# Scalar-engine issue order of row doubling, operand copies and kernel splits in the raw-Bass DLRM tower

A Trainium2 kernel in raw Bass, reviewed for correctness before it was run.

## The reference

~~~python
import numpy as np
import jax
import jax.numpy as jnp
def _softmax(x, axis=-1):
    return jax.nn.softmax(x, axis=axis)
def _gelu(x):
    return jax.nn.gelu(x, approximate=True)
def _silu(x):
    return jax.nn.silu(x)
def _sigmoid(x):
    return jax.nn.sigmoid(x)
def _layernorm(x, axis=-1, eps=1e-05):
    m = jnp.mean(x, axis=axis, keepdims=True)
    v = jnp.var(x, axis=axis, keepdims=True)
    return (x - m) / jnp.sqrt(v + eps)
def _scatter_add(tgt, idx, src, axis=0):
    return tgt.at[idx].add(src)
def _segment_sum(src, seg, n):
    return jax.ops.segment_sum(src, seg, n)
kernel_name = 'mk_dlrm_tower_d1_rec_r8_18a944'
def setup_inputs(seed: int=0):
    np.random.seed(seed)
    _w = jnp.asarray
    def _rec_inputs():
        import jax
        import jax.numpy as jnp
        _tk = jax.random.key(seed)
        dense_ctx = jax.random.normal(jax.random.fold_in(_tk, 190), (512, 16), jnp.float32)
        ids = jnp.stack([jax.random.randint(jax.random.fold_in(_tk, 200 + f), (512,), 0, v, jnp.int32) for f, v in enumerate([1250, 12500, 1250, 1250, 1000, 1250, 12500, 1000, 1000, 12500, 12500, 125000, 125000, 125000, 12500, 1250, 1000, 1250, 1250, 1250, 12500, 12500, 1250, 1250, 1250, 1000, 1250, 1250, 1250, 1000, 1250, 1000])], axis=1)
        tbl_0 = 0.05 * jax.random.normal(jax.random.fold_in(_tk, 500 + 0), (1250, 64), jnp.float32)
        tbl_1 = 0.05 * jax.random.normal(jax.random.fold_in(_tk, 500 + 1), (12500, 64), jnp.float32)
        tbl_2 = 0.05 * jax.random.normal(jax.random.fold_in(_tk, 500 + 2), (1250, 64), jnp.float32)
        tbl_3 = 0.05 * jax.random.normal(jax.random.fold_in(_tk, 500 + 3), (1250, 64), jnp.float32)
        tbl_4 = 0.05 * jax.random.normal(jax.random.fold_in(_tk, 500 + 4), (1000, 64), jnp.float32)
        tbl_5 = 0.05 * jax.random.normal(jax.random.fold_in(_tk, 500 + 5), (1250, 64), jnp.float32)
        tbl_6 = 0.05 * jax.random.normal(jax.random.fold_in(_tk, 500 + 6), (12500, 64), jnp.float32)
        tbl_7 = 0.05 * jax.random.normal(jax.random.fold_in(_tk, 500 + 7), (1000, 64), jnp.float32)
        tbl_8 = 0.05 * jax.random.normal(jax.random.fold_in(_tk, 500 + 8), (1000, 64), jnp.float32)
        tbl_9 = 0.05 * jax.random.normal(jax.random.fold_in(_tk, 500 + 9), (12500, 64), jnp.float32)
        tbl_10 = 0.05 * jax.random.normal(jax.random.fold_in(_tk, 500 + 10), (12500, 64), jnp.float32)
        tbl_11 = 0.05 * jax.random.normal(jax.random.fold_in(_tk, 500 + 11), (125000, 64), jnp.float32)
        tbl_12 = 0.05 * jax.random.normal(jax.random.fold_in(_tk, 500 + 12), (125000, 64), jnp.float32)
        tbl_13 = 0.05 * jax.random.normal(jax.random.fold_in(_tk, 500 + 13), (125000, 64), jnp.float32)
        tbl_14 = 0.05 * jax.random.normal(jax.random.fold_in(_tk, 500 + 14), (12500, 64), jnp.float32)
        tbl_15 = 0.05 * jax.random.normal(jax.random.fold_in(_tk, 500 + 15), (1250, 64), jnp.float32)
        tbl_16 = 0.05 * jax.random.normal(jax.random.fold_in(_tk, 500 + 16), (1000, 64), jnp.float32)
        tbl_17 = 0.05 * jax.random.normal(jax.random.fold_in(_tk, 500 + 17), (1250, 64), jnp.float32)
        tbl_18 = 0.05 * jax.random.normal(jax.random.fold_in(_tk, 500 + 18), (1250, 64), jnp.float32)
        tbl_19 = 0.05 * jax.random.normal(jax.random.fold_in(_tk, 500 + 19), (1250, 64), jnp.float32)
        tbl_20 = 0.05 * jax.random.normal(jax.random.fold_in(_tk, 500 + 20), (12500, 64), jnp.float32)
        tbl_21 = 0.05 * jax.random.normal(jax.random.fold_in(_tk, 500 + 21), (12500, 64), jnp.float32)
        tbl_22 = 0.05 * jax.random.normal(jax.random.fold_in(_tk, 500 + 22), (1250, 64), jnp.float32)
        tbl_23 = 0.05 * jax.random.normal(jax.random.fold_in(_tk, 500 + 23), (1250, 64), jnp.float32)
        tbl_24 = 0.05 * jax.random.normal(jax.random.fold_in(_tk, 500 + 24), (1250, 64), jnp.float32)
        tbl_25 = 0.05 * jax.random.normal(jax.random.fold_in(_tk, 500 + 25), (1000, 64), jnp.float32)
        tbl_26 = 0.05 * jax.random.normal(jax.random.fold_in(_tk, 500 + 26), (1250, 64), jnp.float32)
        tbl_27 = 0.05 * jax.random.normal(jax.random.fold_in(_tk, 500 + 27), (1250, 64), jnp.float32)
        tbl_28 = 0.05 * jax.random.normal(jax.random.fold_in(_tk, 500 + 28), (1250, 64), jnp.float32)
        tbl_29 = 0.05 * jax.random.normal(jax.random.fold_in(_tk, 500 + 29), (1000, 64), jnp.float32)
        tbl_30 = 0.05 * jax.random.normal(jax.random.fold_in(_tk, 500 + 30), (1250, 64), jnp.float32)
        tbl_31 = 0.05 * jax.random.normal(jax.random.fold_in(_tk, 500 + 31), (1000, 64), jnp.float32)
        _rk = jax.random.fold_in(_tk, 7)
        W_top1 = 0.0441942 * jax.random.normal(jax.random.fold_in(_tk, 801), (512, 512), jnp.float32)
        W_top2 = 0.0441942 * jax.random.normal(jax.random.fold_in(_tk, 802), (512, 256), jnp.float32)
        W_top3 = 0.0625 * jax.random.normal(jax.random.fold_in(_tk, 803), (256, 1), jnp.float32)
        b_top1 = jnp.zeros((512,), jnp.float32)
        b_top2 = jnp.zeros((256,), jnp.float32)
        return (dense_ctx, ids, tbl_0, tbl_1, tbl_2, tbl_3, tbl_4, tbl_5, tbl_6, tbl_7, tbl_8, tbl_9, tbl_10, tbl_11, tbl_12, tbl_13, tbl_14, tbl_15, tbl_16, tbl_17, tbl_18, tbl_19, tbl_20, tbl_21, tbl_22, tbl_23, tbl_24, tbl_25, tbl_26, tbl_27, tbl_28, tbl_29, tbl_30, tbl_31, W_top1, b_top1, W_top2, b_top2, W_top3)
    dense_ctx, ids, tbl_0, tbl_1, tbl_2, tbl_3, tbl_4, tbl_5, tbl_6, tbl_7, tbl_8, tbl_9, tbl_10, tbl_11, tbl_12, tbl_13, tbl_14, tbl_15, tbl_16, tbl_17, tbl_18, tbl_19, tbl_20, tbl_21, tbl_22, tbl_23, tbl_24, tbl_25, tbl_26, tbl_27, tbl_28, tbl_29, tbl_30, tbl_31, W_top1, b_top1, W_top2, b_top2, W_top3 = _rec_inputs()
    def _L0_rec_setup():
        import jax, jax.numpy as jnp
        import numpy as np
        BATCH = 1024
        NUM_FIELDS = 32
        EMBED_DIM = 64
        NUM_IX = NUM_FIELDS * (NUM_FIELDS - 1) // 2
        key = jax.random.key(seed)
        kx, kk = jax.random.split(key)
        x = jax.random.normal(kx, (BATCH, NUM_FIELDS, EMBED_DIM), dtype=jnp.float32)
        fan = EMBED_DIM + EMBED_DIM
        limit = float(np.sqrt(6.0 / fan))
        kernel = jax.random.uniform(kk, (EMBED_DIM, NUM_IX, EMBED_DIM), dtype=jnp.float32, minval=-limit, maxval=limit)
        return {'x': x, 'kernel': kernel}
    _L0_rec_all = _L0_rec_setup()
    _L0_rec_in = {k: v for k, v in _L0_rec_all.items() if k in ('kernel',)}
    del _L0_rec_all
    return {'dense_ctx': dense_ctx, 'ids': ids, 'tbl_0': tbl_0, 'tbl_1': tbl_1, 'tbl_2': tbl_2, 'tbl_3': tbl_3, 'tbl_4': tbl_4, 'tbl_5': tbl_5, 'tbl_6': tbl_6, 'tbl_7': tbl_7, 'tbl_8': tbl_8, 'tbl_9': tbl_9, 'tbl_10': tbl_10, 'tbl_11': tbl_11, 'tbl_12': tbl_12, 'tbl_13': tbl_13, 'tbl_14': tbl_14, 'tbl_15': tbl_15, 'tbl_16': tbl_16, 'tbl_17': tbl_17, 'tbl_18': tbl_18, 'tbl_19': tbl_19, 'tbl_20': tbl_20, 'tbl_21': tbl_21, 'tbl_22': tbl_22, 'tbl_23': tbl_23, 'tbl_24': tbl_24, 'tbl_25': tbl_25, 'tbl_26': tbl_26, 'tbl_27': tbl_27, 'tbl_28': tbl_28, 'tbl_29': tbl_29, 'tbl_30': tbl_30, 'tbl_31': tbl_31, 'W_top1': W_top1, 'b_top1': b_top1, 'W_top2': W_top2, 'b_top2': b_top2, 'W_top3': W_top3, 'L0_rec_kernel': _L0_rec_in['kernel']}
def reference(dense_ctx, ids, tbl_0, tbl_1, tbl_2, tbl_3, tbl_4, tbl_5, tbl_6, tbl_7, tbl_8, tbl_9, tbl_10, tbl_11, tbl_12, tbl_13, tbl_14, tbl_15, tbl_16, tbl_17, tbl_18, tbl_19, tbl_20, tbl_21, tbl_22, tbl_23, tbl_24, tbl_25, tbl_26, tbl_27, tbl_28, tbl_29, tbl_30, tbl_31, W_top1, b_top1, W_top2, b_top2, W_top3, L0_rec_kernel):
    import jax
    import jax.numpy as jnp
    def _L0_rec_ref(x, kernel):
        import jax, jax.numpy as jnp
        import numpy as np
        BATCH = 1024
        NUM_FIELDS = 32
        EMBED_DIM = 64
        NUM_IX = NUM_FIELDS * (NUM_FIELDS - 1) // 2
        num_fields = x.shape[1]
        row, col = np.triu_indices(num_fields, k=1)
        p = x[:, row]
        q = x[:, col]
        out = jnp.einsum('bni,oni,bno->bn', p, kernel, q)
        return out
    e = jnp.stack([tbl_0[ids[:, 0]], tbl_1[ids[:, 1]], tbl_2[ids[:, 2]], tbl_3[ids[:, 3]], tbl_4[ids[:, 4]], tbl_5[ids[:, 5]], tbl_6[ids[:, 6]], tbl_7[ids[:, 7]], tbl_8[ids[:, 8]], tbl_9[ids[:, 9]], tbl_10[ids[:, 10]], tbl_11[ids[:, 11]], tbl_12[ids[:, 12]], tbl_13[ids[:, 13]], tbl_14[ids[:, 14]], tbl_15[ids[:, 15]], tbl_16[ids[:, 16]], tbl_17[ids[:, 17]], tbl_18[ids[:, 18]], tbl_19[ids[:, 19]], tbl_20[ids[:, 20]], tbl_21[ids[:, 21]], tbl_22[ids[:, 22]], tbl_23[ids[:, 23]], tbl_24[ids[:, 24]], tbl_25[ids[:, 25]], tbl_26[ids[:, 26]], tbl_27[ids[:, 27]], tbl_28[ids[:, 28]], tbl_29[ids[:, 29]], tbl_30[ids[:, 30]], tbl_31[ids[:, 31]]], axis=1)
    z = _L0_rec_ref(e, L0_rec_kernel)
    z = z.reshape(z.shape[0], -1)
    h = jnp.concatenate([z, dense_ctx], axis=1)
    h = jnp.maximum(h @ W_top1 + b_top1, 0.0)
    h = jnp.maximum(h @ W_top2 + b_top2, 0.0)
    y = h @ W_top3
    return y
_drawn_inputs = setup_inputs
def setup_inputs(seed=0):
    import zlib
    import numpy as np
    out = dict(_drawn_inputs(seed))
    spreads = {'b_top1': (0.0, 0.1), 'b_top2': (0.0, 0.1)}
    factors = {}
    for name, (base, spread) in spreads.items():
        noise = np.random.default_rng([zlib.crc32(name.encode()), seed]).standard_normal(out[name].shape)
        drawn = base * np.exp(spread * noise) if base else spread * noise
        out[name] = jnp.asarray(drawn.astype(out[name].dtype))
    for name, factor in factors.items():
        out[name] = (out[name] * factor).astype(out[name].dtype)
    return out
~~~

## The kernel before

This version deadlocked:

~~~text
DeadlockException: Deadlock detected!
simulate(): machine quiescent with 19 timeline(s) still parked — deadlock:
  core 0 I-1520: parked on DeviceAcquire { device: Engine { engine: PE, component: WAIT_STAGE }, role: OTHER, parts: DeviceParts { mask: 65535, mode: 0 } }
  core 0 I-1520: parked on SemWait { wait: SyncWait { sync_type: semaphore, id: 140, ant_name: Some("doubled"), wait_mode: sem_ge_imm, wait_value: Some(7), wait_reg: None }, receive_overhead_ns: 29 }
  core 0 I-1521: parked on DeviceAcquire { device: Engine { engine: PE, component: WAIT_STAGE }, role: OTHER, parts: DeviceParts { mask: 65535, mode: 0 } }
  core 0 I-1522: parked on DeviceAcquire { device: Engine { engine: PE, component: WAIT_STAGE }, role: OTHER, parts: DeviceParts { mask: 65535, mode: 0 } }
  core 0 I-1523: parked on DeviceAcquire { device: Engine { engine: PE, component: WAIT_STAGE }, role: OTHER, parts: DeviceParts { mask: 65535, mode: 0 } }
  core 0 I-1525: parked on DeviceAcquire { device: Engine { engine: PE, component: WAIT_STAGE }, role: OTHER, parts: DeviceParts { mask: 65535, mode: 0 } }
  core 0 I-367: parked on SemWait { wait: SyncWait { sync_type: semaphore, id: 140, ant_name: Some("doubled"), wait_mode: sem_ge_imm, wait_value: Some(7), wait_reg: None }, receive_overhead_ns: 8 }
  core 0 I-633: parked on SemWait { wait: SyncWait { sync_type: semaphore, id: 141, ant_name: Some("transposed"), wait_mode: sem_ge_imm, wait_value: Some(7), wait_reg: None }, receive_overhead_ns: 8 }
[cut]
~~~

~~~python
from contextlib import ExitStack
import numpy as np
import concourse.bass as bass
from concourse import mybir
from concourse.alu_op_type import AluOpType as ALU
F32, F32R, I32 = mybir.dt.float32, mybir.dt.float32r, mybir.dt.int32
ACT = mybir.ActivationFunctionType
P = 128
BATCH, FIELDS, EMBED = 512, 32, 64
DENSE, HID1, HID2 = 16, 512, 256
NB = BATCH // P
GROUPS = FIELDS // 2
PSUM_BANKS, BANK = 8, 512
BLOCKS = [(j, pair) for j in range(1, FIELDS) for pair in range((j + 1) // 2)]
NBLOCKS = len(BLOCKS)
UNIT = 2
UNITS = [(j, pair, min(UNIT, (j + 1) // 2 - pair)) for j in range(1, FIELDS)
         for pair in range(0, (j + 1) // 2, UNIT)]
NUNITS = len(UNITS)
FIRST_BLOCK = [sum(u[2] for u in UNITS[:k]) for k in range(NUNITS + 1)]
UNITS_THROUGH = [sum(u[0] <= j for u in UNITS) for j in range(FIELDS)]
CHUNK = 64
CHUNKS = NBLOCKS // CHUNK
STRIPS = 4
SEL_W = 62
K_GROUP = 16
K_GROUPS = NBLOCKS // K_GROUP
K_STAGES = 3
K_RING = 8
ROW_RING = 16
M_RING = 4
T_RING = 3
COPY_RING = 2
P_RING = 7
LAG = 3
LO_LAG = 1
LEAD = 3
EARLY = 5
def unit_of_block(t):
    return next(k for k in range(NUNITS) if FIRST_BLOCK[k + 1] > t)
OPERANDS_AFTER, LO_AFTER = {-1: [0, 1]}, {-1: [0, 1]}
_lo_at = -1
for _f in range(2, FIELDS):
    _last = UNITS_THROUGH[_f - 1] - 1
    _at = _last if _f <= EARLY else max(_last - LEAD, _lo_at)
    OPERANDS_AFTER.setdefault(_at, []).append(_f)
    _lo_at = min(_at + LO_LAG, _last)
    LO_AFTER.setdefault(_lo_at, []).append(_f)
SPLIT_AFTER = {-1: [0, 1]}
for _g in range(2, K_GROUPS):
    _at = UNITS_THROUGH[_g - 1] - 1 if _g < K_RING else unit_of_block(K_GROUP * (_g - K_RING + 1) + 8)
    SPLIT_AFTER.setdefault(_at, []).append(_g)
GATHERED = 22
def on_pool(k):
    return UNITS[k][0] >= GATHERED and k % 4 == 3
def pool_units(k):
    return sum(on_pool(i) for i in range(k + 1))
def dve_units(k):
    return k + 1 - pool_units(k)
def tower(nc, ids, tables, kernel_t, consts, w1, dense_t, b1, w2, b2, w3, y):
    ctx = ExitStack()
    with ctx:
        def sb(name, shape, dt=F32):
            return ctx.enter_context(nc.sbuf_tensor(name, shape, dt))
        def ps(name, shape):
            return ctx.enter_context(nc.psum_tensor(name, shape, F32))
        def sem(name):
            return ctx.enter_context(nc.semaphore(name))
        idx = sb("idx", [P, FIELDS * NB], I32)
        rows = sb("rows", [P, ROW_RING, NB, EMBED])
        const = sb("const", [P, P + SEL_W])
        identity, selector = const[:, 0:P], const[:, P:P + SEL_W]
        rows_twice = sb("rows_twice", [P, 2, NB, 2, EMBED])
        e_pair = sb("e_pair", [P, GROUPS, BATCH])
        e_hi = sb("e_hi", [P, M_RING, BATCH], F32R)
        e_lo = sb("e_lo", [P, M_RING, BATCH], F32R)
        k_stage = sb("k_stage", [P, K_STAGES, K_GROUP // 2, P])
        k_split = sb("k_split", [P, K_RING * K_GROUP // 2, 2, P], F32R)
        t_copy = sb("t_copy", [P, COPY_RING, UNIT * BATCH])
        prod = sb("prod", [P, P_RING, UNIT * BATCH])
        z_sb = sb("z_sb", [P, CHUNKS, BATCH])
        dense_sb = sb("dense_sb", [P, BATCH])
        w1_sb = sb("w1_sb", [P, CHUNKS + 1, HID1])
        w2_sb = sb("w2_sb", [P, HID1 // P, HID2])
        w3_sb = sb("w3_sb", [P, HID2 // P])
        b1_sb = sb("b1_sb", [P, HID1 // P])
        b2_sb = sb("b2_sb", [P, HID2 // P])
        h1_sb = rows[:, 0:8].rearrange("p (m f) t e -> p m (f t e)", m=4)
        h2_sb = rows[:, 8:12].rearrange("p (m f) t e -> p m (f t e)", m=2)
        y_sb = rows[0:1, 12:14].rearrange("p f t e -> p (f t e)")
        t_ps = ps("t_ps", [P, T_RING * UNIT, BANK])
        tr_ps = ps("tr_ps", [P, NB, P])
        z_ps = ps("z_ps", [P, BANK])
        ids_arrived = sem("ids_arrived")
        const_arrived = sem("const_arrived")
        weights_arrived = sem("weights_arrived")
        rows_arrived = [sem(f"rows_arrived_{f}") for f in range(FIELDS)]
        k_arrived = [sem(f"k_arrived_{s}") for s in range(K_STAGES)]
        k_hi_done = sem("k_hi_done")
        k_lo_done = sem("k_lo_done")
        doubled = sem("doubled")
        transposed = sem("transposed")
        e_hi_done = sem("e_hi_done")
        e_pair_done = sem("e_pair_done")
        e_lo_done = sem("e_lo_done")
        t_done = sem("t_done")
        t_copied = sem("t_copied")
        prod_done = sem("prod_done")
        pool_prod_done = sem("pool_prod_done")
        summed = sem("summed")
        z_done = sem("z_done")
        h1_ready, h1_act = sem("h1_ready"), sem("h1_act")
        h2_ready, h2_act = sem("h2_ready"), sem("h2_act")
        y_ready, y_done, y_stored = sem("y_ready"), sem("y_done"), sem("y_stored")
        block = ctx.enter_context(nc.Block())
        def halves(g):
            ring = (g % K_RING) * (K_GROUP // 2)
            at = slice(ring, ring + K_GROUP // 2)
            return g % K_STAGES, at, ((slice(0, 64), slice(64, 128), 0), (slice(64, 128), slice(0, 64), 1))
        def wait_for_sum(engine, k):
            if k >= P_RING:
                engine.wait_ge(summed, -(-FIRST_BLOCK[k - P_RING + 1] // STRIPS))
        def freed_units(g):
            return unit_of_block(K_GROUP * (g - K_RING + 1) - 1) + 1
        @block.sync
        def _(sp):
            sp.dma_start(idx[:], ids).then_inc(ids_arrived, 16)
            sp.dma_start(const[:], consts).then_inc(const_arrived, 16)
            for g in range(K_GROUPS):
                if g >= K_STAGES:
                    sp.wait_ge(k_lo_done, 2 * (g - K_STAGES + 1))
                n = K_GROUP // 2
                sp.dma_start(k_stage[:, g % K_STAGES], kernel_t[:, g * n:(g + 1) * n, :]).then_inc(
                    k_arrived[g % K_STAGES], 16)
                if g == K_STAGES:
                    for dst, src in ((w1_sb, w1), (w2_sb, w2), (w3_sb, w3), (b1_sb, b1), (b2_sb, b2),
                                     (dense_sb, dense_t)):
                        sp.dma_start(dst[:], src).then_inc(weights_arrived, 16)
            sp.wait_ge(y_done, 1)
            sp.dma_start(y, y_sb).then_inc(y_stored, 16)
            sp.wait_ge(y_stored, 16)
        @block.gpsimd
        def _(pool):
            pool.wait_ge(ids_arrived, 16)
            for f in range(FIELDS):
                if f >= ROW_RING:
                    pool.wait_ge(doubled, f - ROW_RING + 1)
                for t in range(NB):
                    at = f * NB + t
                    nc.gpsimd.indirect_dma_start(
                        out=rows[:, f % ROW_RING, t, :], out_offset=None, in_=tables[f],
                        in_offset=bass.IndirectOffsetOnAxis(ap=idx[:, at:at + 1], axis=0),
                    ).then_inc(rows_arrived[f], 16)
            for f in range(FIELDS):
                pool.wait_ge(rows_arrived[f], 16 * NB)
            for k in range(NUNITS):
                if on_pool(k):
                    j, pair, n = UNITS[k]
                    pool.wait_ge(t_copied, pool_units(k))
                    wait_for_sum(pool, k)
                    nc.gpsimd.tensor_tensor(
                        prod[:, k % P_RING, 0:n * BATCH], t_copy[:, pool_units(k) % COPY_RING, 0:n * BATCH],
                        e_pair[:, pair:pair + n, :].rearrange("p n b -> p (n b)"), ALU.mult).then_inc(
                            pool_prod_done, 1)
        @block.scalar
        def _(act):
            def double(f):
                act.wait_ge(rows_arrived[f], 16 * NB)
                if f >= 2:
                    act.wait_ge(transposed, f - 1)
                nc.scalar.copy(rows_twice[:, f % 2],
                               rows[:, f % ROW_RING].unsqueeze(2).broadcast_to([P, NB, 2, EMBED])).then_inc(doubled, 1)
            def operands(f):
                act.wait_ge(transposed, f + 1)
                half = slice(64 * (f % 2), 64 * (f % 2) + 64)
                nc.scalar.copy(e_pair[half, f // 2, :], tr_ps[half].rearrange("p t b -> p (t b)")).then_inc(
                    e_pair_done, 1)
                if f >= 1:
                    if f > M_RING:
                        act.wait_ge(t_done, UNITS_THROUGH[f - M_RING])
                    nc.scalar.copy(e_hi[:, f % M_RING, :], tr_ps[:].rearrange("p t b -> p (t b)")).then_inc(
                        e_hi_done, 1)
            def split(g):
                stage, at, parts = halves(g)
                act.wait_ge(k_arrived[stage], 16 * (g // K_STAGES + 1))
                if g >= K_RING:
                    act.wait_ge(t_done, freed_units(g))
                for here, _, col in parts:
                    nc.scalar.copy(k_split[here, at, col, :], k_stage[here, stage]).then_inc(k_hi_done, 1)
            double(0)
            double(1)
            for k in range(-1, NUNITS):
                if k >= 0 and on_pool(k):
                    n = UNITS[k][2]
                    bank = UNIT * (k % T_RING)
                    act.wait_ge(t_done, k + 1)
                    if pool_units(k) > COPY_RING:
                        act.wait_ge(pool_prod_done, pool_units(k) - COPY_RING)
                    nc.scalar.copy(t_copy[:, pool_units(k) % COPY_RING, 0:n * BATCH],
                                   t_ps[:, bank:bank + n, :].rearrange("p n b -> p (n b)")).then_inc(t_copied, 1)
                for f in OPERANDS_AFTER.get(k, ()):
                    operands(f)
                for g in SPLIT_AFTER.get(k, ()):
                    split(g)
                for f in OPERANDS_AFTER.get(k, ()):
                    if 0 < f < FIELDS - 1:
                        double(f + 1)
                done = FIRST_BLOCK[max(k - LAG, 0)] // CHUNK
                before = FIRST_BLOCK[max(k - 1 - LAG, 0)] // CHUNK
                for c in range(before, done):
                    act.wait_ge(summed, (c + 1) * CHUNK // STRIPS)
                    nc.scalar.copy(z_sb[:, c, :], z_ps[:]).then_inc(z_done, 1)
            act.wait_ge(summed, NBLOCKS // STRIPS)
            nc.scalar.copy(z_sb[:, CHUNKS - 1, :], z_ps[:]).then_inc(z_done, 1)
            act.wait_ge(weights_arrived, 16 * 6)
            for m in range(0, HID1 // P, 2):
                act.wait_ge(h1_ready, m + 1)
                nc.scalar.activation(h1_sb[:, m, :], t_ps[:, m, :], ACT.Relu, bias=b1_sb[:, m:m + 1]).then_inc(
                    h1_act, 1)
            act.wait_ge(h2_ready, 1)
            nc.scalar.activation(h2_sb[:, 0, :], t_ps[:, 4, :], ACT.Relu, bias=b2_sb[:, 0:1]).then_inc(h2_act, 1)
            act.wait_ge(y_ready, 1)
            nc.scalar.copy(y_sb, z_ps[0:1, :]).then_inc(y_done, 1)
        @block.vector
        def _(dve):
            def operands(f):
                if f >= 1:
                    dve.wait_ge(e_hi_done, f)
                    nc.vector.tensor_tensor(
                        e_lo[:, f % M_RING, :], tr_ps[:].rearrange("p t b -> p (t b)"),
                        e_hi[:, f % M_RING, :].bitcast(F32), ALU.subtract).then_inc(e_lo_done, 1)
            def split(g):
                stage, at, parts = halves(g)
                for n, (here, there, col) in enumerate(parts):
                    dve.wait_ge(k_hi_done, 2 * g + n + 1)
                    nc.vector.tensor_tensor(k_split[there, at, col, :], k_stage[here, stage],
                                            k_split[here, at, col, :].bitcast(F32),
                                            ALU.subtract).then_inc(k_lo_done, 1)
            for k in range(-1, NUNITS):
                if k >= 0 and not on_pool(k):
                    j, pair, n = UNITS[k]
                    if pair + n == (j + 1) // 2 or pair == 0:
                        dve.wait_ge(e_pair_done, min(2 * (pair + n), j + 1))
                    wait_for_sum(dve, k)
                    dve.wait_ge(t_done, k + 1)
                    bank = UNIT * (k % T_RING)
                    nc.vector.tensor_tensor(
                        prod[:, k % P_RING, 0:n * BATCH], t_ps[:, bank:bank + n, :].rearrange("p n b -> p (n b)"),
                        e_pair[:, pair:pair + n, :].rearrange("p n b -> p (n b)"), ALU.mult).then_inc(prod_done, 1)
                for f in LO_AFTER.get(k, ()):
                    operands(f)
                for g in SPLIT_AFTER.get(k, ()):
                    split(g)
            dve.wait_ge(weights_arrived, 16 * 6)
            for m in range(1, HID1 // P, 2):
                dve.wait_ge(h1_ready, m + 1)
                nc.vector.tensor_scalar(h1_sb[:, m, :], t_ps[:, m, :], b1_sb[:, m:m + 1], 0.0, ALU.add,
                                        ALU.max).then_inc(h1_act, 1)
            dve.wait_ge(h2_ready, 2)
            nc.vector.tensor_scalar(h2_sb[:, 1, :], t_ps[:, 5, :], b2_sb[:, 1:2], 0.0, ALU.add,
                                    ALU.max).then_inc(h2_act, 1)
        @block.tensor
        def _(pe):
            def transpose(f):
                if f >= 1:
                    pe.wait_ge(e_pair_done, f)
                if f >= 2:
                    pe.wait_ge(e_lo_done, f - 1)
                pe.wait_ge(doubled, f + 1)
                for t in range(NB):
                    last = nc.tensor.transpose(tr_ps[:, t, :], rows_twice[:, f % 2, t].rearrange("p h e -> p (h e)"),
                                               identity)
                last.then_inc(transposed, 1)
            def sum_up(first):
                chunk, within = divmod(first, CHUNK)
                if chunk and not within:
                    pe.wait_ge(z_done, chunk)
                last_unit = unit_of_block(first + STRIPS - 1)
                pe.wait_ge(prod_done, dve_units(last_unit))
                if pool_units(last_unit):
                    pe.wait_ge(pool_prod_done, pool_units(last_unit))
                r = within // STRIPS
                for s in range(STRIPS):
                    k = unit_of_block(first + s)
                    col = (first + s - FIRST_BLOCK[k]) * BATCH
                    last = nc.tensor.matmul(
                        z_ps[32 * s:32 * s + 32, :], selector[:, SEL_W - 32 - 2 * r:SEL_W - 2 * r],
                        prod[:, k % P_RING, col:col + BATCH], start=(within == 0),
                        stop=(within == CHUNK - STRIPS))
                last.then_inc(summed, 1)
            pe.wait_ge(const_arrived, 16)
            sums = 0
            for k in range(-1, NUNITS):
                if k >= 0:
                    j, pair, n = UNITS[k]
                    if pair == 0:
                        pe.wait_ge(e_lo_done, j)
                    if k >= T_RING:
                        if on_pool(k - T_RING):
                            pe.wait_ge(t_copied, pool_units(k - T_RING))
                        else:
                            pe.wait_ge(prod_done, dve_units(k - T_RING))
                    for i in range(n):
                        t = FIRST_BLOCK[k] + i
                        if t % K_GROUP == 0:
                            pe.wait_ge(k_lo_done, 2 * (t // K_GROUP + 1))
                        tile = k_split[:, t // 2 % (K_RING * K_GROUP // 2), t % 2, :]
                        bank = t_ps[:, UNIT * (k % T_RING) + i, :]
                        nc.tensor.matmul(bank, tile, e_hi[:, j % M_RING, :], start=True, stop=False)
                        last = nc.tensor.matmul(bank, tile, e_lo[:, j % M_RING, :], start=False, stop=True)
                    last.then_inc(t_done, 1)
                for f in OPERANDS_AFTER.get(k, ()):
                    transpose(f)
                while sums + STRIPS <= FIRST_BLOCK[max(k - LAG + 1, 0)]:
                    sum_up(sums)
                    sums += STRIPS
            while sums < NBLOCKS:
                sum_up(sums)
                sums += STRIPS
            pe.wait_ge(weights_arrived, 16 * 6)
            pe.wait_ge(z_done, CHUNKS)
            for m in range(HID1 // P):
                cols = slice(m * P, (m + 1) * P)
                nc.tensor.matmul(t_ps[:, m, :], w1_sb[:, CHUNKS, cols], dense_sb[:], start=True, stop=False)
                for c in range(CHUNKS):
                    last = nc.tensor.matmul(t_ps[:, m, :], w1_sb[:, c, cols], z_sb[:, c, :], start=False,
                                            stop=(c == CHUNKS - 1))
                last.then_inc(h1_ready, 1)
            pe.wait_ge(h1_act, HID1 // P)
            for m in range(HID2 // P):
                for c in range(HID1 // P):
                    last = nc.tensor.matmul(t_ps[:, 4 + m, :], w2_sb[:, c, m * P:(m + 1) * P], h1_sb[:, c, :],
                                            start=(c == 0), stop=(c == HID1 // P - 1))
                last.then_inc(h2_ready, 1)
            pe.wait_ge(h2_act, HID2 // P)
            for c in range(HID2 // P):
                last = nc.tensor.matmul(z_ps[0:1, :], w3_sb[:, c:c + 1], h2_sb[:, c, :], start=(c == 0),
                                        stop=(c == HID2 // P - 1))
            last.then_inc(y_ready, 1)
def kernel(**inputs):
    import concourse.bacc as bacc
    from concourse.bass_utils import run_bass_kernel_spmd
    pair_index = {}
    for i in range(FIELDS):
        for j in range(i + 1, FIELDS):
            pair_index[i, j] = len(pair_index)
    ids = np.asarray(inputs["ids"]).reshape(NB, P, FIELDS).transpose(1, 2, 0).reshape(P, FIELDS * NB)
    k_in = np.asarray(inputs["L0_rec_kernel"])
    w1_in = np.asarray(inputs["W_top1"])
    k_t = np.zeros((P, NBLOCKS // 2, 2, EMBED), k_in.dtype)
    w1 = np.zeros((CHUNKS + 1, P, HID1), w1_in.dtype)
    for t, (j, pair) in enumerate(BLOCKS):
        for h in range(2):
            i = 2 * pair + h
            if i < j:
                n = pair_index[i, j]
                k_t[64 * (t % 2):64 * (t % 2) + 64, t // 2, h, :] = k_in[:, n, :]
                within = t % CHUNK
                w1[t // CHUNK, 32 * (within % STRIPS) + 2 * (within // STRIPS) + h] = w1_in[n]
    w1[CHUNKS, 0:DENSE] = w1_in[len(pair_index):]
    dense_in = np.asarray(inputs["dense_ctx"])
    dense_t = np.zeros((P, BATCH), dense_in.dtype)
    dense_t[0:DENSE] = dense_in.T
    consts = np.zeros((P, P + SEL_W), np.float32)
    consts[:, 0:P] = np.eye(P)
    consts[0:64, P + 30] = 1.0
    consts[64:128, P + 31] = 1.0
    arrays = {
        "ids": ids,
        **{f"table_{f}": np.asarray(inputs[f"tbl_{f}"]) for f in range(FIELDS)},
        "kernel_t": k_t.reshape(P, NBLOCKS // 2, 2 * EMBED),
        "consts": consts,
        "w1": w1.transpose(1, 0, 2),
        "dense_t": dense_t,
        "b1": np.asarray(inputs["b_top1"]).reshape(HID1 // P, P).T,
        "w2": np.asarray(inputs["W_top2"]).reshape(HID1 // P, P, HID2).transpose(1, 0, 2),
        "b2": np.asarray(inputs["b_top2"]).reshape(HID2 // P, P).T,
        "w3": np.asarray(inputs["W_top3"]).reshape(HID2 // P, P).T,
    }
    arrays = {n: np.ascontiguousarray(a) for n, a in arrays.items()}
    nc = bacc.Bacc("TRN2", target_bir_lowering=False, num_devices=1)
    ap = {n: nc.dram_tensor(n, a.shape, mybir.dt.from_np(a.dtype), kind="ExternalInput").ap()
          for n, a in arrays.items()}
    y = nc.dram_tensor("y", (1, BATCH), F32, kind="ExternalOutput").ap()
    tower(nc, ap["ids"], [ap[f"table_{f}"] for f in range(FIELDS)], ap["kernel_t"], ap["consts"], ap["w1"],
          ap["dense_t"], ap["b1"], ap["w2"], ap["b2"], ap["w3"], y)
    result = run_bass_kernel_spmd(nc, [arrays], core_ids=[0])
    return np.asarray(result.results[0]["y"]).reshape(BATCH, 1)
~~~

## The change

The scalar engine feeds the transposes: `double(f)` lays each gathered field out twice in `rows_twice`, the tensor engine transposes it into `tr_ps`, and `operands(f)` copies it out as `e_pair` and `e_hi`. The schedule brings some fields forward, so two fields can follow the same unit. The change doubles each next field between the operand copies of one step, and doubles the field for the following step after that step's kernel splits. Every transpose should then find its doubled rows ready, while the splits stay ahead of work that is needed later.

~~~diff
--- before.py
+++ after.py
@@ -187,9 +187,8 @@
                     act.wait_ge(t_done, freed_units(g))
                 for here, _, col in parts:
                     nc.scalar.copy(k_split[here, at, col, :], k_stage[here, stage]).then_inc(k_hi_done, 1)
             double(0)
-            double(1)
             for k in range(-1, NUNITS):
                 if k >= 0 and on_pool(k):
                     n = UNITS[k][2]
                     bank = UNIT * (k % T_RING)
@@ -197,15 +196,17 @@
                     if pool_units(k) > COPY_RING:
                         act.wait_ge(pool_prod_done, pool_units(k) - COPY_RING)
                     nc.scalar.copy(t_copy[:, pool_units(k) % COPY_RING, 0:n * BATCH],
                                    t_ps[:, bank:bank + n, :].rearrange("p n b -> p (n b)")).then_inc(t_copied, 1)
-                for f in OPERANDS_AFTER.get(k, ()):
+                fields = OPERANDS_AFTER.get(k, [])
+                for f in fields:
                     operands(f)
+                    if f != fields[-1]:
+                        double(f + 1)
                 for g in SPLIT_AFTER.get(k, ()):
                     split(g)
-                for f in OPERANDS_AFTER.get(k, ()):
-                    if 0 < f < FIELDS - 1:
-                        double(f + 1)
+                if fields and fields[-1] + 1 < FIELDS:
+                    double(fields[-1] + 1)
                 done = FIRST_BLOCK[max(k - LAG, 0)] // CHUNK
                 before = FIRST_BLOCK[max(k - 1 - LAG, 0)] // CHUNK
                 for c in range(before, done):
                     act.wait_ge(summed, (c + 1) * CHUNK // STRIPS)
~~~

## The check

The check is the build for the chip, then a run in the instruction-level simulator with its race detector on. The run must end, and the outputs must be finite and agree with the reference within bounds. The ways it can end:

A. it passes
B. a data race: two accesses to the same memory (SBUF, PSUM or DRAM) that nothing orders, a PSUM bank conflict among them
C. a semaphore race: a wait that different increments can meet, or an increment or clear that is not ordered with a wait and can change what the wait sees
D. deadlock or hang: instructions wait on each other for ever, whether the build finds the cycle, the simulator stops, or the run times out
E. NaN or inf turns up in an output or on the way
F. wrong values: finite, but they differ from the reference by more than the check allows
G. a read of memory that was never written or still holds another tile's data, or an access out of bounds
H. the build refuses the kernel: no space, an operand or instruction that the hardware rules do not allow, or a check of the builder such as low-precision accumulation
I. the chip stops the program with an error

## The review, before the run

**The old cycle.** `OPERANDS_AFTER` comes out as -1:[0,1], 0:[2], 1:[3], 2:[4], 3:[5,6], 4:[7], 6:[8], 8:[9], 11:[10], and one field per entry after that. At k=3 the old code ran `operands(6)`, which waits `transposed` >= 7, before `double(6)`. `transpose(6)` waits `doubled` >= 7, which is the report.

**New Scalar order.** k=-1 runs op 0, double 1, op 1, split 0 and 1, double 2. k=0 to 2 end with double 3, 4 and 5. k=3 runs op 5, double 6, op 6, split 5, double 7. Each field is doubled once, in order, and field 31 ends the chain through `fields[-1] + 1 < FIELDS`. Thus `doubled` >= f+1 still means field f.

**k=3 across engines.**
- `double(6)` needs `transposed` >= 5, met after k=2.
- `transpose(6)` needs `e_pair_done` >= 6 (op 5), `e_lo_done` >= 5 and `doubled` >= 7.
- Vector runs `operands(5)` before `split(5)` at k=3, so its wait on the later Scalar split closes no cycle.
- `e_hi(6)` needs `t_done` >= 2, already met.
- At k=4, `transpose(7)` needs `e_lo_done` >= 6. Vector reaches that after unit 4, whose `t_done` precedes the transpose.

**Later trips.** `max(_last - LEAD, _lo_at)` keeps each transpose at or after the previous field's low part. At k=14, split 8 waits only for op 11; `double(11)` ran at k=11 and low part 10 at k=12.

**Sums.** There are 256 blocks and 136 units. Before unit k's transposes, PE has summed floor(FB[k-3]/4) groups. `wait_for_sum` asks for ceil(FB[k-6]/4). Three units hold at least 4 blocks, so this is met. `z_done` for a chunk is produced at Scalar trip k and first needed no earlier than PE's end of trip k+1.

**Buffers.**
- `rows_twice`: two slots, guarded by `act.wait_ge(transposed, f - 1)`.
- `rows`: 16 slots, guarded by `doubled` >= f-15. The h1, h2 and y views are written only after all sums.
- `tr_ps`: `transpose` waits for `e_pair_done` and `e_lo_done`. The low part waits for `e_hi_done`, so Scalar and Vector do not read the bank together.
- `e_hi`/`e_lo`: `UNITS_THROUGH[f - M_RING]` covers the last matmul on the slot. Vector inherits this through `e_hi_done`.
- `k_stage`: the DMA waits `k_lo_done` >= 2(g-2). `k_split`: `freed_units(g)` covers group g-8.
- `t_ps`: PE waits `t_copied` or `prod_done` for unit k-3. The final matmuls wait `z_done` >= 4, which follows every product.
- `prod` and `t_copy`: seven and two slots, guarded by `summed` and `pool_prod_done`.
- PSUM: 6+1+1 banks. `z_ps` strips occupy separate quadrants, each with its own start; the Trainium skill's "PSUM — Partial Sum Buffer" puts the clear at bank × quadrant.

**Semaphores.** `rows_arrived` (64), `weights_arrived` (96) and `h1_act` (4) are waited at their full totals. `k_arrived` reuse is ordered by `k_lo_done`. Other counters have one incrementing engine.

**Layout and numerics.** The selector slice puts sums at row 32s+2r+h, matching `w1`. For odd j the entry i=j has zero weights, and `e_pair` for j is written before that product. High and low parts make four products, so precision stays near fp32. The two SBUF inputs of each split subtraction share a quadrant.

**Least trust.** Pool's unit 135 reads field 31 of `e_pair` and waits only on `t_copied` and `summed`. The order rests on Scalar completing `e_pair(31)` before the later `t_copy`. The Trainium skill's "TensorE: Matmul & The Clock Gate" calls that engine's queue strict FIFO, so this is ordered. The run past k=3 is also new ground, since the previous version never reached it.

The previous version built and reached simulation with the same instructions.

A 0.88, B 0.04, C 0.01, D 0.03, E 0.005, F 0.02, G 0.005, H 0.005, I 0.005.

Forecast: A.

## The result

The version passed the check.

## Why

The earlier run decides where the risk lay. `OPERANDS_AFTER` has two entries with two fields: -1:[0,1] and 3:[5,6]. Field 6 gets `max(5 - 3, 3)` = 3, the same unit as field 5.

**The old stop.** In the old Scalar stream at k=3, `operands(6)` came first and `double(6)` after it. On PE, `transpose(6)` stood at `pe.wait_ge(doubled, f + 1)`, value 7. On Scalar, `operands(6)` stood at `act.wait_ge(transposed, f + 1)`, also 7. PE therefore waited for a copy that Scalar would issue only after PE's own result. The message shows both: I-1520 on PE waits for `doubled` at 7, and I-633 waits for `transposed` at 7. Scalar's other wait on `transposed` reaches 7 only in `double(8)`, which comes later.

**The new order at k=3.** Scalar now issues `operands(5)`, `double(6)`, `operands(6)`, `split(5)`, `double(7)`.
- `double(6)` waits for `transposed` >= 5, which is field 4, transposed at k=2.
- `transpose(6)` wants `e_pair_done` >= 6 from `operands(5)`, `e_lo_done` >= 5 from Vector at k=3, and `doubled` >= 7.
- `double(7)` waits for `transposed` >= 6, which is field 5.

Each of these producers stands earlier than its consumer.

**The counts.** At k=-1 the order is `double(0)`, `operands(0)`, `double(1)`, `operands(1)`, splits, `double(2)`. `if f != fields[-1]` and the trailing `double(fields[-1] + 1)` split the work so that each field is doubled once, in ascending order. Were the guard missing, field 2 would be doubled twice at k=-1, and `doubled` would no longer stand for field numbers. As the code is written, the build would also stop at field 31, where `double(32)` would index past the end of `rows_arrived` (not run).

**The two-slot buffer.** `double` waits at `act.wait_ge(transposed, f - 1)`, so field f-2 has left its slot. Waiting for f would close no cycle either: in the new order `double(f)` follows `operands(f-1)`, which already waits for `transposed` >= f. Waiting for f + 1 would close one, since `transpose(f)` needs `double(f)` (not run).

**The shared PSUM bank.** `transpose(f)` overwrites `tr_ps` only after `e_pair_done` >= f and `e_lo_done` >= f-1. Vector reads the bank only after `dve.wait_ge(e_hi_done, f)`, so Scalar's two copies are over by then.

**The splits.** `split(5)` stands before `double(7)`, as it did in the old order; `transpose(7)` needs that doubling at k=4. It waits only for its DMA. That DMA waits for `k_lo_done` >= 6, which Vector supplies with group 2 at k=0. Group 8 at k=14 also waits for `t_done` >= 10, long passed. No split waits for a field not yet doubled.

**The sums.** Before unit k, PE has issued floor(FIRST_BLOCK[k-3]/4) sums, and the `prod` ring needs ceil(FIRST_BLOCK[k-6]/4). Three units hold at least four blocks, so the ring asks for no sum that PE issues after unit k.

**The late read of `e_pair`.** Unit 135 runs on Pool and reads field 31 after `pool.wait_ge(t_copied, pool_units(k))` and the wait on `summed`, with no wait on `e_pair_done`. Scalar issues `operands(31)` before that unit's `t_copy`, so Scalar's order carries it.

The passing run shows that the program ends, that the detector saw no race and that the values agree. The old run never reached field 6's operands, so everything later rests on this one pass. It does not show the error's size, the slack at each wait or the effect of any slip named above.

## On a chip

No chip run is shown. Pool's read of `e_pair` for field 31 rests on Scalar finishing in order, with no wait on `e_pair_done` in between; a chip run would test that under real timing. The pass also leaves open whether the chip's split-float32r matmuls give the same accuracy, since nothing shown measures that.

## The review in hindsight

The forecast was right. The deciding step was walking k=3 through the new Scalar order and reading each wait as a number: "`transpose(6)` needs `e_pair_done` >= 6 (op 5), `e_lo_done` >= 5 and `doubled` >= 7." It first matched the old message to k=3, where two fields share a unit, then checked that Vector's wait on Scalar's `split(5)` closed no cycle.

It also went past the repaired place, to the sum ring, the `z_ps` hand-over and the first recycled split at k=14. That mattered because the earlier run had stopped before them.

There are two small errors. "split 8 waits only for op 11" leaves out the split's own waits, on its DMA and on `t_done` >= 10, which are met as well. "Other counters have one incrementing engine" does not hold for `h2_act`, which both Scalar and Vector increment. That does no harm: PE waits with `pe.wait_ge(h2_act, HID2 // P)`, the full total of two, just as for `h1_act`. The wait of `double(7)` on `transposed` >= 6 was left unstated, and it too is met.

## What to carry to other kernels

When a schedule table can give two items to one step, walk that step with real numbers: a loop that consumes all items before it prepares the next one can wait on itself, as the earlier run did at field 6. After such a loop is reordered, check that each item is still prepared exactly once and in order, because the counters stand for item numbers. Then check the trips beyond the old stopping point, since the failed run says nothing about them.
